# Moving the two residual additions of the fast path from the Vector engine into PSUM accumulation on TensorE, with ScalarE evacuating the results

A Trainium2 kernel in raw Bass, reviewed for correctness before it was run.

## The reference

~~~python
import numpy as np
import jax
import jax.numpy as jnp
def _softmax(x, axis=-1):
    return jax.nn.softmax(x, axis=axis)
def _gelu(x):
    return jax.nn.gelu(x, approximate=True)
def _silu(x):
    return jax.nn.silu(x)
def _sigmoid(x):
    return jax.nn.sigmoid(x)
def _layernorm(x, axis=-1, eps=1e-05):
    m = jnp.mean(x, axis=axis, keepdims=True)
    v = jnp.var(x, axis=axis, keepdims=True)
    return (x - m) / jnp.sqrt(v + eps)
def _scatter_add(tgt, idx, src, axis=0):
    return tgt.at[idx].add(src)
def _segment_sum(src, seg, n):
    return jax.ops.segment_sum(src, seg, n)
kernel_name = 'mk_adj_resnorm_d2_adj_r2_454210'
def setup_inputs(seed: int=0):
    np.random.seed(seed)
    _w = jnp.asarray
    def _rec_inputs():
        import jax
        import jax.numpy as jnp
        _gk = jax.random.key(seed)
        x = -0.0002928 + 1 * jax.random.normal(jax.random.fold_in(_gk, 1), (16, 512, 128), jnp.float32)
        _a = jax.random.bernoulli(jax.random.fold_in(_gk, 2), 0.03125, (16, 512, 512))
        _a = jnp.logical_or(_a, jnp.swapaxes(_a, -1, -2))
        _a = jnp.logical_or(_a, jnp.eye(512, dtype=bool))
        _af = _a.astype(jnp.float32)
        _af = _af * jax.random.uniform(jax.random.fold_in(_gk, 3), (16, 512, 512), jnp.float32, 0.05, 4.42607)
        adj = _af
        return (x, adj)
    x, adj = _rec_inputs()
    def _L0_gnn_setup():
        import math
        import jax, jax.numpy as jnp
        import numpy as np
        B, N, D, H = (32, 256, 128, 8)
        HD = D // H
        key = jax.random.key(seed)
        ks = jax.random.split(key, 9)
        h = jax.random.normal(ks[0], (B, N, D), dtype=jnp.float32)
        edge = jax.random.normal(ks[1], (B, N, N), dtype=jnp.float32)
        adj = jax.random.uniform(ks[2], (B, N, N)) < 0.5
        adj_mask = adj | jnp.eye(N, dtype=bool)[None]
        s = 1.0 / math.sqrt(D)
        W_q = jax.random.normal(ks[3], (D, D), dtype=jnp.float32) * s
        W_k = jax.random.normal(ks[4], (D, D), dtype=jnp.float32) * s
        W_v = jax.random.normal(ks[5], (D, D), dtype=jnp.float32) * s
        W_e = jax.random.normal(ks[6], (H, 1), dtype=jnp.float32)
        W_o = jax.random.normal(ks[7], (D, D), dtype=jnp.float32) * s
        return {'h': h, 'edge': edge, 'adj_mask': adj_mask, 'W_q': W_q, 'W_k': W_k, 'W_v': W_v, 'W_e': W_e, 'W_o': W_o}
    _L0_gnn_all = _L0_gnn_setup()
    _L0_gnn_in = {k: v for k, v in _L0_gnn_all.items() if k in ('W_q', 'W_k', 'W_v', 'W_e', 'W_o')}
    del _L0_gnn_all
    def _L1_gnn_setup():
        import jax, jax.numpy as jnp
        import numpy as np
        DIM = 128
        HEADS = 8
        BS = 8
        N = 512
        NEG = -1000000000.0
        key = jax.random.key(seed)
        ks = jax.random.split(key, 8)
        feats = jax.random.normal(ks[0], (BS, N, DIM), dtype=jnp.float32)
        adj_mat = (jax.random.uniform(ks[1], (BS, N, N)) < 0.1).astype(jnp.float32)
        s = 1.0 / np.sqrt(DIM)
        fc_w = jax.random.normal(ks[2], (DIM, DIM * HEADS), dtype=jnp.float32) * s
        fc_b = jnp.zeros((DIM * HEADS,), dtype=jnp.float32)
        q_w = jax.random.normal(ks[3], (DIM, 1), dtype=jnp.float32) * s
        q_b = jnp.zeros((1,), dtype=jnp.float32)
        k_w = jax.random.normal(ks[4], (DIM, 1), dtype=jnp.float32) * s
        k_b = jnp.zeros((1,), dtype=jnp.float32)
        fp_w = jax.random.normal(ks[5], (DIM * HEADS, DIM), dtype=jnp.float32) * (1.0 / np.sqrt(DIM * HEADS))
        fp_b = jnp.zeros((DIM,), dtype=jnp.float32)
        return {'feats': feats, 'adj_mat': adj_mat, 'fc_w': fc_w, 'fc_b': fc_b, 'q_w': q_w, 'q_b': q_b, 'k_w': k_w, 'k_b': k_b, 'fp_w': fp_w, 'fp_b': fp_b}
    _L1_gnn_all = _L1_gnn_setup()
    _L1_gnn_in = {k: v for k, v in _L1_gnn_all.items() if k in ('fc_w', 'fc_b', 'q_w', 'q_b', 'k_w', 'k_b', 'fp_w', 'fp_b')}
    del _L1_gnn_all
    return {'x': x, 'adj': adj, 'L0_gnn_W_q': _L0_gnn_in['W_q'], 'L0_gnn_W_k': _L0_gnn_in['W_k'], 'L0_gnn_W_v': _L0_gnn_in['W_v'], 'L0_gnn_W_e': _L0_gnn_in['W_e'], 'L0_gnn_W_o': _L0_gnn_in['W_o'], 'L1_gnn_fc_w': _L1_gnn_in['fc_w'], 'L1_gnn_fc_b': _L1_gnn_in['fc_b'], 'L1_gnn_q_w': _L1_gnn_in['q_w'], 'L1_gnn_q_b': _L1_gnn_in['q_b'], 'L1_gnn_k_w': _L1_gnn_in['k_w'], 'L1_gnn_k_b': _L1_gnn_in['k_b'], 'L1_gnn_fp_w': _L1_gnn_in['fp_w'], 'L1_gnn_fp_b': _L1_gnn_in['fp_b']}
def reference(x, adj, L0_gnn_W_q, L0_gnn_W_k, L0_gnn_W_v, L0_gnn_W_e, L0_gnn_W_o, L1_gnn_fc_w, L1_gnn_fc_b, L1_gnn_q_w, L1_gnn_q_b, L1_gnn_k_w, L1_gnn_k_b, L1_gnn_fp_w, L1_gnn_fp_b):
    import jax
    import jax.numpy as jnp
    def _L0_gnn_ref(h, edge, adj_mask, W_q, W_k, W_v, W_e, W_o):
        import math
        import jax, jax.numpy as jnp
        import numpy as np
        B, N, D, H = (32, 256, 128, 8)
        HD = D // H
        b, n, _ = h.shape
        q = (h @ W_q.T).reshape(b, n, H, HD).transpose(0, 2, 1, 3)
        k = (h @ W_k.T).reshape(b, n, H, HD).transpose(0, 2, 1, 3)
        v = (h @ W_v.T).reshape(b, n, H, HD).transpose(0, 2, 1, 3)
        edge_bias = jnp.einsum('bij,h->bhij', edge, W_e[:, 0])
        scores = jnp.einsum('bhid,bhjd->bhij', q, k) / math.sqrt(HD) + edge_bias
        scores = jnp.where(adj_mask[:, None], scores, -jnp.inf)
        attn = jax.nn.softmax(scores, axis=-1)
        out = jnp.einsum('bhij,bhjd->bhid', attn, v)
        out = out.transpose(0, 2, 1, 3).reshape(b, n, D)
        return out @ W_o.T
    def _L1_gnn_ref(feats, adj_mat, fc_w, fc_b, q_w, q_b, k_w, k_b, fp_w, fp_b):
        import jax, jax.numpy as jnp
        import numpy as np
        DIM = 128
        HEADS = 8
        BS = 8
        N = 512
        NEG = -1000000000.0
        bs, n, dim = feats.shape
        feat_proj = (feats @ fc_w + fc_b).reshape(bs, n, HEADS, dim).transpose(0, 2, 1, 3)
        q = feat_proj @ q_w + q_b
        k = feat_proj @ k_w + k_b
        logits = q + jnp.swapaxes(k, -1, -2)
        masked = logits + (1.0 - adj_mat[:, None]) * NEG
        masked = jax.nn.leaky_relu(masked, negative_slope=0.01)
        attn = jax.nn.softmax(masked, axis=-1)
        out = attn @ feat_proj
        out = out.transpose(0, 2, 1, 3).reshape(bs, n, HEADS * dim)
        out = out @ fp_w + fp_b + feats
        return jax.nn.sigmoid(out)
    x = _layernorm(x + _L0_gnn_ref(x, adj, adj, L0_gnn_W_q, L0_gnn_W_k, L0_gnn_W_v, L0_gnn_W_e, L0_gnn_W_o), axis=-1)
    x = _layernorm(x + _L1_gnn_ref(x, adj, L1_gnn_fc_w, L1_gnn_fc_b, L1_gnn_q_w, L1_gnn_q_b, L1_gnn_k_w, L1_gnn_k_b, L1_gnn_fp_w, L1_gnn_fp_b), axis=-1)
    return x
_drawn_inputs = setup_inputs
def setup_inputs(seed=0):
    import zlib
    import numpy as np
    out = dict(_drawn_inputs(seed))
    spreads = {'L1_gnn_fc_b': (0.0, 0.495), 'L1_gnn_fp_b': (0.0, 0.55)}
    factors = {}
    for name, (base, spread) in spreads.items():
        noise = np.random.default_rng([zlib.crc32(name.encode()), seed]).standard_normal(out[name].shape)
        drawn = base * np.exp(spread * noise) if base else spread * noise
        out[name] = jnp.asarray(drawn.astype(out[name].dtype))
    for name, factor in factors.items():
        out[name] = (out[name] * factor).astype(out[name].dtype)
    return out
~~~

## The kernel before

This version passed the check below.

Parts that the change does not touch are left out, as marked.

~~~python
import concourse.bass as bass
from concourse import mybir
from contextlib import ExitStack
def gnn_kernel(nc, x, adj, W_q, W_k, W_v, W_e, W_o, fc_w, fc_b, q_w, q_b, k_w, k_b, fp_w, fp_b, out):
    fp32 = mybir.dt.float32
    bf16 = mybir.dt.bfloat16
    i32 = mybir.dt.int32
    ALU = mybir.AluOpType
    ACT = mybir.ActivationFunctionType
    AX_X = mybir.AxisListType.X
    B, N, D = x.shape
    H = W_e.shape[0]
    HD = D // H
    P = 128
    NT = N // P
    HG = P // 32
    G = H // HG
    NEG = -1000000000.0
    MASKED = -3.0e38
    BIG = 1.0e30
    EPS = 1e-5
    ctx = ExitStack()
    with ctx:
        def sb(name, shape, dt=fp32):
            return ctx.enter_context(nc.sbuf_tensor(name, shape, dt))
        def sem(name):
            return ctx.enter_context(nc.semaphore(name))
        HALF = 2 * H
        PARTS = ((0, 0), (0, 1), (1, 0), (1, 1), (0, 2), (2, 0))
        KR = HD * len(PARTS)
        ident = sb("ident", [P, P])
        identb = sb("identb", [P, P], bf16)
        ones = sb("ones", [P, P])
# ... lines 34 to 38 left out
        wvT = sb("wvT", [P, P])
        woT = sb("woT", [P, P])
        wqTg = sb("wqTg", [P, G, P])
        wkTg = sb("wkTg", [P, G, P])
# ... lines 43 to 46 left out
        fpb = sb("fpb", [P, D])
        wf = sb("wf", [P, D])
        bf = sb("bf", [P, D])
        qw = sb("qw", [P, D])
# ... lines 51 to 69 left out
        X = sb("X", [P, NT, D])
        XR = sb("XR", [P, NT, D])
        A = [sb(f"A{i}", [P, NT, N]) for i in range(2)]
        AT = [sb(f"AT{i}", [P, 2, NT, N]) for i in range(2)]
        MT = sb("MT", [P, NT, N])
        QK = [sb(f"QK{i}", [P, 2, H, N], bf16) for i in range(2)]
        SPL = sb("SPL", [P, 2, 3, N], bf16)
        RES = sb("RES", [P, 2, N])
        V = [sb(f"V{i}", [P, NT, H, 32]) for i in range(2)]
        TE = [sb(f"TE{i}", [P, 2, N]) for i in range(4)]
        XT = sb("XT", [P, N])
        MX = [sb(f"MX{i}", [P, NT, 8]) for i in range(2)]
        OH = sb("OH", [P, NT, N], bf16)
        PT = [sb(f"PT{i}", [P, NT, N], bf16) for i in range(2)]
        OS = sb("OS", [P, G, N])
        RD = [sb(f"RD{i}", [P, G, NT, HG]) for i in range(2)]
        ON = sb("ON", [P, NT, H, HD])
        ONT = sb("ONT", [P, N])
        Y = sb("Y", [P, NT, D])
        ST = sb("ST", [P, NT, 6])
        MV = sb("MV", [P, 2, NT, 2])
        VAR = sb("VAR", [P, 2, NT])
        RS = sb("RS", [P, 2, NT])
        NM = sb("NM", [P, 2, NT])
        X1 = sb("X1", [P, NT, D])
        CS = sb("CS", [P, 3, NT, D], bf16)
        CR = sb("CR", [P, NT, D])
        XB = sb("XB", [P, NT, D])
        XH = sb("XH", [P, NT, D])
        GT = sb("GT", [P, N])
        Z = sb("Z", [P, NT, D])
        TH = sb("TH", [P, NT, D])
        U = sb("U", [P, NT, D])
        OUT = sb("OUT", [P, NT, D])
        CD = sb("CD", [P, 1])
        CK = [A[0][:, t, 0:B * NT * 2].rearrange("p (b t k) -> p b t k", t=NT, k=2) for t in range(4)]
        CR2 = A[1][:, 0, :].rearrange("p (b r) -> p b r", b=B)
        wq_rows, wk_rows, wv_rows, wo_rows = (A[1][:, 0, i * P:(i + 1) * P] for i in range(4))
        fcT = A[1][:, 1:3, :].rearrange("p t n -> p (t n)").rearrange("p (h d) -> p h d", h=H)
        fcB = AT[1][:, 0, 0:2, :].rearrange("p t n -> p (t n)").rearrange("p (h d) -> p h d", h=H)
        prod = AT[1][:, 1, 0:2, :].rearrange("p t n -> p (t n)").rearrange("p (h d) -> p h d", h=H)
        gx = X
        gadj = A[0]
        gbias = A[1]
        gxT = XT
        qkf = QK[0][:].rearrange("p a h n -> p (a h n)").bitcast(fp32)
# ... lines 116 to 121 left out
        gmax = sb("gmax", [P, 1])
        gp = TE[1][:, 0, :]
        gsum = sb("gsum", [P, 1])
        grec = sb("grec", [P, 1])
        gpT = CR
        go = sb("go", [P, D])
        goT = sb("goT", [P, P])
        gx1 = X1
        gy = OUT
        gfp = AT[0][:].rearrange("p a t n -> p (a t n)").rearrange("p (t n) -> p t n", t=NT)
        gkrow = AT[1][:].rearrange("p a t n -> p (a t) n")
        gprod = TE[2][:].rearrange("p a n -> p (a n)").rearrange("p (h d) -> p h d", h=H)
        gql = sb("gql", [P, NT, H])
        gkl = sb("gkl", [P, NT, H])
        gqc = sb("gqc", [P, H])
        gdiag = Z
        gln = sb("gln", [P, D])
        gst = sb("gst", [P, 8])
        gstat = ST
        gmv = sb("gmv", [P, NT, 2])
        gvar = sb("gvar", [P, NT])
        grstd = sb("grstd", [P, NT])
        gz = sb("gz", [P, D])
        scratch = nc.dram_tensor("qk_parts", (2, P, 2, 3, N), bf16, kind="Internal").ap()
        bank = [ctx.enter_context(nc.psum_tensor(f"bank{i}", [P, 512], fp32)) for i in range(8)]
        S_BANK, O_BANK, M_BANK = bank[0:4], bank[4:6], bank[6:8]
        s_w = sem("s_w")
        s_c = sem("s_c")
        s_wT_ps = sem("s_wT_ps")
        s_wT = sem("s_wT")
        s_fold_ps = sem("s_fold_ps")
# ... lines 153 to 163 left out
        a_in = sem("a_in")
        xr_in = sem("xr_in")
        spl_out = sem("spl_out")
        stack_in = sem("stack_in")
        out_st = sem("out_st")
        p_full = sem("p_full")
        p_act = sem("p_act")
        p_dve = sem("p_dve")
        p_pool = sem("p_pool")
        qk_ready = sem("qk_ready")
        biased = sem("biased")
        exped = sem("exped")
        pv_done = sem("pv_done")
        onehot = sem("onehot")
        maxed = sem("maxed")
        m_full = sem("m_full")
        m_act = sem("m_act")
        recip = sem("recip")
        normed = sem("normed")
        t_full = sem("t_full")
        t_act = sem("t_act")
        t_th = sem("t_th")
        t_y = sem("t_y")
        t_z = sem("t_z")
        t_u = sem("t_u")
        t_mv = sem("t_mv")
        t_rs = sem("t_rs")
        t_x1 = sem("t_x1")
        t_cs = sem("t_cs")
        t_xb = sem("t_xb")
        t_out = sem("t_out")
        g_in = sem("g_in")
        g_xT_ps = sem("g_xT_ps")
        g_xT = sem("g_xT")
        g_proj_ps = sem("g_proj_ps")
        g_proj = sem("g_proj")
        g_tile = sem("g_tile")
        g_score = [sem("g_score0")]
        g_max = [sem("g_max0"), sem("g_max1")]
# ... lines 203 to 224 left out
        WEIGHT_LOADS = 16
        nc.disable_value_cache = True
        signs = []
        def turn(eng, b):
# ... lines 229 to 231 left out
        def general_sync(sp):
            with sp.Fori(0, B) as b:
                needed, k = turn(sp, b)
                f = k + 1
                with sp.If(needed > 0):
# ... lines 237 to 239 left out
                    sp.dma_start(out[bass.ds(b, 1)].rearrange("o (t p) d -> p (o t) d", p=P), gy[:]).then_inc(g_out, 16)
        def general_scalar(act):
            with act.Fori(0, B) as b:
                needed, k = turn(act, b)
                f = k + 1
                with act.If(needed > 0):
                    for layer in (0, 1):
                        with act.Fori(0, NT) as it:
                            t = k * NT + it
                            for h in range(H):
                                r = t * H + h
                                act.wait_ge(g_max[layer], r + 1)
                                nc.scalar.activation(gp[:], gt2[:], ACT.Exp, bias=gmax[:, 0:1],
                                                     accum_out=gsum[:, 0:1]).then_inc(g_exp[layer], 1)
                            if layer:
                                act.wait_ge(g_z, t + 1)
                                nc.scalar.activation(gln[:], gz[:], ACT.Tanh, scale=0.5).then_inc(g_sig, 1)
        def layernorm(dve, dst, src, layer, f):
            for t in range(NT):
# ... lines 259 to 379 left out
        def general_tensor(pe):
            with pe.Fori(0, B) as b:
                needed, k = turn(pe, b)
                f = k + 1
                with pe.If(needed > 0):
# ... lines 385 to 395 left out
                    with pe.Fori(0, NT) as it:
# ... lines 397 to 399 left out
                        for h in range(H):
                            r = t * H + h
                            c = 32 * (h % HG)
                            mm(bank[0][:], gqt[c:c + 32, h // HG, :], gk[c:c + 32, h // HG, :]).then_inc(g_score[0], 1)
                            pe.wait_ge(g_exp[0], r + 1)
                            for j in range(NT):
                                last = nc.tensor.transpose(bank[2][:, j * P:(j + 1) * P], gp[:, j * P:(j + 1) * P], ident[:])
                            last.then_inc(g_pT_ps[0], 1)
                            pe.wait_ge(g_pT[0], r + 1)
                            for j in range(NT):
                                last = mm(bank[3][:, h * HD:(h + 1) * HD], gpT[:, j, :], gv[:, j, h * HD:(h + 1) * HD],
                                          j == 0, j == NT - 1)
                            last.then_inc(g_o_ps[0], 1)
                        pe.wait_ge(g_o[0], t + 1)
                        nc.tensor.transpose(bank[5][:, 0:P], go[:], ident[:]).then_inc(g_oT_ps[0], 1)
                        pe.wait_ge(g_oT[0], t + 1)
                        mm(bank[4][:, 0:D], goT[:], woT[:]).then_inc(g_y_ps[0], 1)
                    pe.wait_ge(g_x1, f)
                    for t in range(NT):
                        last = nc.tensor.transpose(bank[0][:, t * P:(t + 1) * P], gx1[:, t, :], ident[:])
                    last.then_inc(g_x1T_ps, 1)
                    pe.wait_ge(g_x1T, f)
                    for jt in range(NT):
                        if jt:
                            pe.wait_ge(g_fp, k * NT + jt)
                        for half in range(2):
                            cols = slice(half * 512, half * 512 + 512)
                            mm(bank[1 + half][:], gxT[:, jt * P:(jt + 1) * P], fcw[:, cols], True, False)
                            last = mm(bank[1 + half][:], ones[0:1, :], fcb[0:1, cols], False, True)
                        last.then_inc(g_fp_ps, 1)
                    for h in range(H):
                        pe.wait_ge(g_diag, k * H + h + 1)
                        if h:
                            pe.wait_ge(g_krow, k * H + h)
                        mm(bank[3][:], ones[:], gdiag[:].rearrange("p t n -> p (t n)")).then_inc(g_krow_ps, 1)
                    with pe.Fori(0, NT) as it:
                        t = k * NT + it
                        for h in range(H):
                            r = t * H + h
                            pe.wait_ge(g_exp[1], r + 1)
                            for j in range(NT):
                                last = nc.tensor.transpose(bank[2][:, j * P:(j + 1) * P], gp[:, j * P:(j + 1) * P], ident[:])
                            last.then_inc(g_pT_ps[1], 1)
                            pe.wait_ge(g_pT[1], r + 1)
                            for j in range(NT):
                                last = mm(bank[3][:, 0:D], gpT[:, j, :], gfp[:, j, h * D:(h + 1) * D], j == 0, j == NT - 1)
                            last.then_inc(g_o_ps[1], 1)
                            pe.wait_ge(g_o[1], r + 1)
                            nc.tensor.transpose(bank[5][:, 0:P], go[:], ident[:]).then_inc(g_oT_ps[1], 1)
                            pe.wait_ge(g_oT[1], r + 1)
                            last = mm(bank[4][:, 0:D], goT[:], fpw[:, h, :], h == 0, h == H - 1)
                        last.then_inc(g_y_ps[1], 1)
                    pe.wait_ge(g_out, f * 16)
# ... lines 453 to 465 left out
            @property
            def index(self):
                return bass.ds(self.base + self.off, 1)
        def bodies(eng, body):
            def peeled(m):
                body(Graph(m), m % 2, *(0 <= m + rel < B for rel in (1, 0, -1, -2)))
            for m in (-1, 0, 1):
                peeled(m)
            with eng.Fori(2, B - 3, 2) as n:
                even = Graph(n, 0, eng)
                body(even, 0, True, True, True, True)
                body(even.up(1), 1, True, True, True, True)
            for m in range(B - 2, B + 2):
                peeled(m)
        USES = (
            ("fold", 1, t_z, 0, 1, -2), ("xT", 0, p_act, 0, 8, 1), ("t2g1", 1, normed, 1, 2, -1), ("q", 0, p_dve, 0, 6, 1),
            ("k", 1, p_dve, 1, 6, 1), ("onT", 0, t_act, 1, 3, -1), ("v", 1, p_act, 3, 8, 1), ("wo", 0, t_y, 0, 1, -1),
            ("a0", 1, p_act, 4, 8, 1), ("a1", 0, p_act, 5, 8, 1), ("oh0", 1, m_act, 1, 3, 0), ("t2g0", 0, normed, 0, 2, 0),
            ("a2", 1, p_act, 6, 8, 1), ("oh1", 0, m_act, 2, 3, 0), ("a3", 1, p_act, 7, 8, 1), ("gather", 0, t_act, 2, 3, -1))
        NAMES = [u[0] for u in USES]
        def bank_free(pe, name, n):
            i = NAMES.index(name)
            for turn_back in (0, 1):
                first_back = i - 2 if turn_back == 0 else len(USES) - 1 - ((len(USES) - 1 - i) % 2)
                for back in range(first_back, -1, -2):
                    _, _, s, ev, per, rel = USES[back]
                    m = n.up(rel - turn_back)
                    if not m.static or 0 <= m.base + m.off < B:
                        pe.wait_ge(s, m.at(per, ev))
                        return
        def rows(src, m):
            src = src[m.index] if not m.static else src[m.base + m.off:m.base + m.off + 1]
            return src.rearrange("o (t p) d -> p (o t) d", p=P)
        def mbank(name):
            return M_BANK[USES[NAMES.index(name)][1]]
        def mm(o, l, r, start=True, stop=True):
            return nc.tensor.matmul(o, l, r, start=start, stop=stop)
        def fast_tensor(pe, n, p, nxt, main, bef, bef2):
            def scores(m, s, par):
# ... lines 505 to 507 left out
                for e in range(2):
                    c = 2 * hp + e
                    h = g * HG + c
                    if not (m.static and m.base + m.off == 0 and s < 2):
                        pe.wait_ge(biased, m.at(2 * HALF, 2 * (s - 2) + e))
                    mm(S_BANK[c][:], QK[par][0:KR, 1, h, jt * P:(jt + 1) * P], QK[par][0:KR, 0, h, :]).then_inc(qk_ready, 1)
            def values(m, quad, par):
                g, jt = quad // NT, quad % NT
# ... lines 516 to 522 left out
                last.then_inc(pv_done, 1)
            def shared(name, when=True):
                if when:
                    bank_free(pe, name, n)
                return when
            nx, pv, pv2 = n.up(1), n.up(-1), n.up(-2)
            for s in range(HALF):
                if main and s < HALF - 1:
                    scores(n, s + 1, p)
                if s == HALF - 1 and nxt:
                    scores(nx, 0, 1 - p)
                if bef and s == 1:
                    values(pv, 2 * NT - 1, 1 - p)
                if main and s >= 3 and s % 2:
                    values(n, (s - 3) // 2, p)
                if s == 1 and shared("fold", bef2):
                    pe.wait_ge(t_act, pv2.at(3, 2))
                    for t in range(NT):
                        last = mm(mbank("fold")[:, t * P:(t + 1) * P], GT[:, t * P:(t + 1) * P], wf[:])
                    last.then_inc(t_full, 1)
                if s == 2 and shared("xT", nxt):
                    pe.wait_ge(x_in, nx.at(1, 0, 16))
                    for t in range(NT):
                        last = nc.tensor.transpose(mbank("xT")[:, t * P:(t + 1) * P], X[:, t, :], ident[:])
                    last.then_inc(p_full, 1)
                if s == 3 and shared("t2g1", bef):
                    pe.wait_ge(t_act, pv.at(3, 0))
                    for t in range(NT):
                        last = nc.tensor.transpose(mbank("t2g1")[:, t * P:(t + 1) * P], OS[:, 1, t * P:(t + 1) * P], ident[:])
                    last.then_inc(t_full, 1)
                if s == 4 and nxt:
                    shared("q")
                    pe.wait_ge(p_act, nx.at(8, 0))
                    mm(mbank("q")[:], wqT[:], XT[:]).then_inc(p_full, 1)
                    shared("k")
                    mm(mbank("k")[:], wkT[:], XT[:]).then_inc(p_full, 1)
                if s == 5 and shared("onT", bef):
                    pe.wait_ge(normed, pv.at(2, 1))
                    for t in range(NT):
                        last = nc.tensor.transpose(mbank("onT")[:, t * P:(t + 1) * P],
                                                   ON[:, t, :, :].rearrange("p h d -> p (h d)"), ident[:])
                    last.then_inc(t_full, 1)
                if s == 6 and shared("v", nxt):
                    for t in range(NT):
                        last = mm(mbank("v")[:, t * P:(t + 1) * P], XT[:, t * P:(t + 1) * P], wvT[:])
                    last.then_inc(p_full, 1)
                if s == 7 and shared("wo", bef):
                    pe.wait_ge(t_act, pv.at(3, 1))
                    for t in range(NT):
                        last = mm(mbank("wo")[:, t * P:(t + 1) * P], ONT[:, t * P:(t + 1) * P], woT[:])
                    last.then_inc(t_full, 1)
                def adjT(j):
                    if shared(f"a{j}", nxt):
                        pe.wait_ge(a_in, nx.at(1, 0, 16))
                        for t in range(NT):
                            last = nc.tensor.transpose(mbank(f"a{j}")[:, t * P:(t + 1) * P],
                                                       A[1 - p][:, t, j * P:(j + 1) * P], ident[:])
                        last.then_inc(p_full, 1)
                def onehotT(k):
                    if shared(f"oh{k}", main):
                        pe.wait_ge(onehot, n.at(4, 3))
                        o = mbank(f"oh{k}")[:].bitcast(bf16)
                        for j in range(2):
                            for t in range(NT):
                                last = nc.tensor.transpose(o[:, j * N + t * P:j * N + (t + 1) * P],
# ... lines 588 to 595 left out
                if s == 11:
                    if shared("t2g0", main):
                        pe.wait_ge(m_act, n.at(3, 0))
                        for t in range(NT):
                            last = nc.tensor.transpose(mbank("t2g0")[:, t * P:(t + 1) * P], OS[:, 0, t * P:(t + 1) * P],
                                                       ident[:])
                        last.then_inc(m_full, 1)
                    adjT(2)
                if s == 12:
                    onehotT(1)
                if s == 13:
                    adjT(3)
                if s >= 13 and bef:
                    k = s - 13
                    if k == 0:
                        shared("gather")
                        pe.wait_ge(m_act, pv.at(3, 2))
                    pe.wait_ge(t_cs, pv.at(3, k))
                    for j in range(NT):
                        last = mm(mbank("gather")[:], CS[:, k, j, :], PT[1 - p][:, j, :], k == 0 and j == 0,
                                  k == 2 and j == NT - 1)
                    if k == 2:
                        last.then_inc(t_full, 1)
                if bef and not nxt and not main and s == 10:
                    pe.wait_ge(s_bad, 1)
                    mm(S_BANK[0][0:B, 0:1], checks[:], ones[:, 0:1]).then_inc(s_cnt_ps, 1)
                    pe.wait_ge(s_cnt, 1)
                    mm(S_BANK[1][0:1, 0:2 * B + 1], fcol[:], tri[:]).then_inc(s_ord_ps, 1)
        def fast_scalar(act, n, p, nxt, main, bef, bef2):
            nx, pv, pv2 = n.up(1), n.up(-1), n.up(-2)
            def take(per, sem_, ev, m, out_, in_, done):
                act.wait_ge(sem_, m.at(per, ev))
                nc.scalar.copy(out_, in_).then_inc(done, 1)
            for s in range(HALF):
                if main:
                    act.wait_ge(biased, n.at(2 * HALF, 2 * s + 1))
                    nc.scalar.activation(TE[s % 4][:], TE[s % 4][:], ACT.Exp).then_inc(exped, 1)
                if s == 2 and bef:
                    take(8, pv_done, 7, pv, OS[:, 1, :], O_BANK[1][:], t_act)
                if s == 2 and nxt:
                    take(8, p_full, 0, nx, XT[:], mbank("xT")[:], p_act)
                if s == 4 and nxt:
                    if not (n.static and n.base + n.off == -1):
                        act.wait_ge(spl_out, n.at(1, 0, 16))
                    take(8, p_full, 1, nx, SPL[:, 0, 0, :], mbank("q")[:], p_act)
                    take(8, p_full, 2, nx, SPL[:, 1, 0, :], mbank("k")[:], p_act)
                if s == 6 and bef:
                    take(5, t_full, 1, pv, ONT[:], mbank("onT")[:], t_act)
                if s == 7 and nxt:
                    act.wait_ge(p_full, nx.at(8, 3))
                    act.wait_ge(s_vones, 1)
                    nc.scalar.copy(V[1 - p][:, :, :, 0:HD].rearrange("p t h d -> p (t h) d"),
                                   mbank("v")[:].rearrange("p (h d) -> p h d", d=HD)).then_inc(p_act, 1)
                if s == 10 and main:
                    take(8, pv_done, 3, n, OS[:, 0, :], O_BANK[0][:], m_act)
                for j, when in enumerate((8, 9, 11, 13)):
                    if s == when and nxt:
                        take(8, p_full, 4 + j, nx, AT[1 - p][:, 0, j, :], mbank(f"a{j}")[:], p_act)
                for k, when in enumerate((10, 12)):
                    if s == when and main:
                        act.wait_ge(m_full, n.at(3, 2 * k))
                        nc.scalar.copy(PT[p][:, 2 * k:2 * k + 2, :].rearrange("p t n -> p (t n)"),
                                       mbank(f"oh{k}")[:].bitcast(bf16)).then_inc(m_act, 1)
                if s == 3 and bef2:
                    act.wait_ge(t_z, pv2.at(1, 0))
                    nc.scalar.activation(TH[:], Z[:], ACT.Tanh, scale=0.5).then_inc(t_th, 1)
                if s == 15 and bef:
                    take(5, t_full, 3, pv, GT[:], mbank("gather")[:], t_act)
        def which_need_general(dve):
            m2, b2, l2, w2 = CK
            dve.drain()
            nc.vector.tensor_scalar(m2, tops[:], -1.0, 1.0, ALU.mult, ALU.add)
            dve.drain()
            nc.vector.tensor_scalar(b2, m2, NEG, None, ALU.mult)
            dve.drain()
            nc.vector.tensor_scalar(w2, b2, 0.0, None, ALU.max)
            nc.vector.tensor_scalar(m2, b2, 0.0, None, ALU.min)
            dve.drain()
            nc.vector.tensor_scalar(l2, m2, 0.01, None, ALU.mult)
            nc.vector.tensor_tensor(b2, w2, m2, ALU.subtract)
            dve.drain()
# ... lines 677 to 705 left out
        def fast_vector(dve, n, p, nxt, main, bef, bef2):
            nx, pv, pv2 = n.up(1), n.up(-1), n.up(-2)
            def bias(s, e):
                g, jt, hp = s // (2 * NT), (s // 2) % NT, s % 2
# ... lines 710 to 722 left out
            def side(s, part):
                if main and s < NT and part == 0:
                    nc.vector.max(MX[p][:, s, :], A[p][:, s, :]).then_inc(maxed, 1)
                if main and s < NT and part == 1:
                    dve.wait_ge(maxed, n.at(4, s))
                    if s == 0 and not (n.static and n.base + n.off == 0):
                        dve.wait_ge(m_full, n.up(-1).at(3, 2))
                    nc.vector.tensor_scalar(OH[:, s, :], A[p][:, s, :], MX[p][:, s, 0:1], None, ALU.is_ge).then_inc(onehot, 1)
                def norm(g, m, full, ev, per, name, rd):
                    o = mbank(name)[:].rearrange("p (t h c) -> p t h c", t=NT, h=HG)
                    if part == 0:
                        dve.wait_ge(full, m.at(per, ev))
                        nc.vector.reciprocal(rd[:, g, :, :], o[:, :, :, HD]).then_inc(recip, 1)
                    else:
                        dve.wait_ge(recip, m.at(2, g))
                        nc.vector.tensor_tensor(
                            ON[:, :, g * HG:(g + 1) * HG, :], o[:, :, :, 0:HD],
                            rd[:, g, :, :].rearrange("p t (h o) -> p t h o", o=1).to_broadcast([P, NT, HG, HD]),
                            ALU.mult).then_inc(normed, 1)
                if s == 4 and bef:
                    norm(1, pv, t_full, 0, 5, "t2g1", RD[1 - p])
                if (s, part) == (5, 0) and bef:
                    nc.vector.tensor_copy(denoms[:, pv.index, :].rearrange("p o r -> p (o r)"),
                                          RD[1 - p][:].rearrange("p g t h -> p (g t h)"))
                if (s, part) == (4, 0) and main:
                    nc.vector.tensor_copy(tops[:, n.index, :, :].rearrange("p o t k -> p (o t) k"), MX[p][:, :, 0:2])
                if s == 12 and main:
                    norm(0, n, m_full, 1, 3, "t2g0", RD[p])
                if s == 5 and nxt:
                    dve.wait_ge(p_act, nx.at(8, 1 + part))
                    nc.vector.tensor_tensor(RES[:, part, :], mbank("qk"[part])[:], SPL[:, part, 0, :],
                                            ALU.subtract).then_inc(p_dve, 1)
                if bef and (s, part) == (8, 0):
                    dve.wait_ge(t_full, pv.at(5, 2))
                    dve.wait_ge(xr_in, pv.at(1, 0, 16))
                    nc.vector.tensor_tensor(Y[:].rearrange("p t d -> p (t d)"), mbank("wo")[:],
                                            XR[:].rearrange("p t d -> p (t d)"), ALU.add).then_inc(t_y, 1)
                for layer, src, m, made, stats_at, mean_at, when in (
                        (0, Y, pv, t_y, (8, 1), (9, 0), bef), (1, U, pv2, t_u, (5, 1), (6, 1), bef2)):
                    if when and (s, part) == stats_at:
                        dve.wait_ge(made, m.at(1, 0))
                        for t in range(NT):
                            nc.vector.bn_stats(ST[:, t, :], src[:, t, :])
                    if when and (s, part) == mean_at:
                        dve.drain()
                        for t in range(NT):
                            last = nc.vector.bn_aggr(MV[:, layer, t, :], ST[:, t, :])
                        last.then_inc(t_mv, 1)
                for j, when in enumerate(((9, 1), (10, 1), (12, 0), (14, 1))):
                    if nxt and (s, part) == when:
                        dve.wait_ge(p_act, nx.at(8, 4 + j))
                        nc.vector.tensor_scalar(MT[:, j, :], AT[1 - p][:, 0, j, :], 0.0, -BIG, ALU.is_equal,
                                                ALU.mult).then_inc(p_dve, 1)
                if bef2 and (s, part) == (2, 1):
                    dve.wait_ge(t_full, pv2.at(5, 4))
                    dve.wait_ge(t_xb, pv2.at(1, 0))
                    nc.vector.tensor_tensor(Z[:].rearrange("p t d -> p (t d)"), mbank("fold")[:],
                                            XB[:].rearrange("p t d -> p (t d)"), ALU.add).then_inc(t_z, 1)
                if bef2 and (s, part) == (5, 0):
                    dve.wait_ge(t_th, pv2.at(1, 0))
                    nc.vector.scalar_tensor_tensor(U[:].rearrange("p t d -> p (t d)"), TH[:].rearrange("p t d -> p (t d)"), 0.5,
                                                   XH[:].rearrange("p t d -> p (t d)"), ALU.mult, ALU.add).then_inc(t_u, 1)
            for s in range(HALF):
                for part in range(2):
                    if main:
                        bias(s, part)
                    side(s, part)
                    if bef and not nxt and not main and (s, part) == (9, 0):
                        which_need_general(dve)
        def fast_gpsimd(pool, n, p, nxt, main, bef, bef2):
            nx, pv, pv2 = n.up(1), n.up(-1), n.up(-2)
            G_ = nc.gpsimd
            def alone(m):
                if not m.static:
                    G_.tensor_tensor(CD[:], mhalf[:, 0:1], mhalf[:, 0:1], ALU.mult)
            flat = lambda m: m[:].rearrange("p t d -> p (t d)")
            if nxt:
                for a in range(2):
                    pool.wait_ge(p_dve, nx.at(6, a))
                    alone(n)
                    G_.tensor_scalar(SPL[:, a, 1, :], RES[:, a, :], 1.0, 0.0, ALU.mult, ALU.add)
                    pool.drain()
                    G_.tensor_tensor(SPL[:, a, 2, :], RES[:, a, :], SPL[:, a, 1, :], ALU.subtract).then_inc(p_pool, 1)
            def scale(layer, dst, src, done):
                pool.wait_ge(t_mv, (pv, pv2)[layer].at(2, layer))
                alone(n)
                G_.tensor_scalar(VAR[:, layer, :], MV[:, layer, :, 1], 1.0, EPS, ALU.mult, ALU.add)
# ... lines 810 to 817 left out
            def masked(j):
                if nxt:
                    pool.wait_ge(p_dve, nx.at(6, 2 + j))
                    G_.tensor_tensor(AT[1 - p][:, 1, j, :], AT[1 - p][:, 0, j, :], MT[:, j, :], ALU.subtract)
                    pool.drain()
                    G_.tensor_tensor(AT[1 - p][:, 0, j, :], AT[1 - p][:, 0, j, :], MT[:, j, :], ALU.add).then_inc(p_pool, 1)
            if bef2:
                scale(1, OUT, U, t_out)
                pool.wait_ge(t_out, pv2.at(1, 0))
                pool.dma_start(rows(out, pv2), OUT[:]).then_inc(out_st, 16)
            if bef:
                scale(0, X1, Y, t_x1)
                pool.drain()
                G_.tensor_scalar(flat(CS[:, 0]), flat(X1), 1.0, 0.0, ALU.mult, ALU.add).then_inc(t_cs, 1)
# ... lines 832 to 837 left out
            masked(0)
            if bef:
                G_.tensor_tensor(XB[:], X1[:], bf[:].rearrange("p (o d) -> p o d", o=1).to_broadcast([P, NT, D]), ALU.add)
                G_.tensor_scalar(flat(XH), flat(X1), 1.0, 0.5, ALU.mult, ALU.add).then_inc(t_xb, 1)
            for j in range(1, NT):
                masked(j)
            if bef2:
                pool.wait_ge(out_st, pv2.at(1, 0, 16))
        def fast_sync(sp, n, p, nxt, main, bef, bef2):
            nx, pv, pv2 = n.up(1), n.up(-1), n.up(-2)
            first = n.static and n.base + n.off == -1
            second = n.static and n.base + n.off == 0
            at = lambda m, *a: m.at(*a) if m.static else sp.snap(m.at(*a))
            pv_first = pv.static and pv.base + pv.off == 0
            if nxt:
                x_free = at(n, 8, 0)
                parts_made, parts_out = at(nx, 6, 1), at(nx, 1, 0, 16)
                if not first and not second:
                    onehots, scored = at(n.up(-1), 4, 3), at(n, 2 * HALF, 0)
            if bef and not pv_first:
                added = at(pv2, 1, 0)
            if nxt:
# ... lines 860 to 865 left out
            if bef:
                if not pv_first:
                    sp.wait_ge(t_y, added)
                sp.dma_start(XR[:], rows(x, pv)).then_inc(xr_in, 16)
            if nxt:
                sp.wait_ge(p_pool, parts_made)
# ... lines 872 to 900 left out
        def _(pool):
            pool.memset(ident[:], 0.0).then_inc(s_c, 1)
            pool.memset(tri[:, 0:2 * B], 0.0).then_inc(s_c, 1)
            pool.wait_ge(s_c, 2)
# ... lines 905 to 922 left out
        @block.scalar
        def _(act):
            act.wait_ge(s_const, 1)
            bodies(act, lambda *a: fast_scalar(act, *a))
            where_needed(act, general_scalar)
# ... lines 928 to 992 left out
        def _(pe):
# ... lines 994 to 997 left out
            for h in range(H):
                nc.tensor.transpose(bank[1 + h // 4][:, (h % 4) * P:(h % 4 + 1) * P], fcw[:, h * D:(h + 1) * D], ident[:])
            nc.tensor.transpose(bank[3][:, 0:H], fcb8[:], ident[0:H, 0:H]).then_inc(s_wT_ps, 1)
            pe.wait_ge(s_fold_in, 1)
            for h in range(H):
                mm(bank[4][:, 0:D], fcT[:, h, :], fpw[:, h, :], h == 0, h == H - 1)
            for h in range(H):
                mm(bank[5][:, 0:D], fcB[:, h, :], fpw[:, h, :], h == 0, h == H - 1)
            mm(bank[6][:, 0:4 * H], ones[:], nsq[:]).then_inc(s_fold_ps, 1)
            pe.wait_ge(s_const, 1)
            bodies(pe, lambda *a: fast_tensor(pe, *a))
            where_needed(pe, general_tensor)
_INS = ['x', 'adj', 'L0_gnn_W_q', 'L0_gnn_W_k', 'L0_gnn_W_v', 'L0_gnn_W_e', 'L0_gnn_W_o', 'L1_gnn_fc_w', 'L1_gnn_fc_b',
        'L1_gnn_q_w', 'L1_gnn_q_b', 'L1_gnn_k_w', 'L1_gnn_k_b', 'L1_gnn_fp_w', 'L1_gnn_fp_b']
def kernel(**inputs):
# ... lines 1013 to 1018 left out
    for name in _INS:
        a = _np.ascontiguousarray(inputs[name])
        arrays[f"in_{name}_dram"] = a
        args.append(nc.dram_tensor(f"in_{name}_dram", a.shape, _mybir.dt.from_np(a.dtype), kind="ExternalInput").ap())
    o = nc.dram_tensor("out_0_dram", inputs["x"].shape, _mybir.dt.float32, kind="ExternalOutput").ap()
# ... lines 1024 to 1027 left out
~~~

## The change

The fast path adds two residuals to matmul results: the input `XR` to the layer-0 output projection, and the biased `XB` to the layer-1 folded projection. The change does both additions on TensorE, where an identity matmul opens the PSUM group and the projection accumulates on top. ScalarE then copies `Y` out of PSUM and takes the tanh straight from the `fold` bank, so the buffer `Z` and semaphore `t_z` go away. This takes two PSUM-source additions off the Vector engine and lets `U` be computed one step earlier.

~~~diff
--- before.py
+++ after.py
@@ -96,9 +96,8 @@
         CR = sb("CR", [P, NT, D])
         XB = sb("XB", [P, NT, D])
         XH = sb("XH", [P, NT, D])
         GT = sb("GT", [P, N])
-        Z = sb("Z", [P, NT, D])
         TH = sb("TH", [P, NT, D])
         U = sb("U", [P, NT, D])
         OUT = sb("OUT", [P, NT, D])
         CD = sb("CD", [P, 1])
@@ -133,9 +132,9 @@
         gprod = TE[2][:].rearrange("p a n -> p (a n)").rearrange("p (h d) -> p h d", h=H)
         gql = sb("gql", [P, NT, H])
         gkl = sb("gkl", [P, NT, H])
         gqc = sb("gqc", [P, H])
-        gdiag = Z
+        gdiag = U
         gln = sb("gln", [P, D])
         gst = sb("gst", [P, 8])
         gstat = ST
         gmv = sb("gmv", [P, NT, 2])
@@ -183,9 +182,8 @@
         t_full = sem("t_full")
         t_act = sem("t_act")
         t_th = sem("t_th")
         t_y = sem("t_y")
-        t_z = sem("t_z")
         t_u = sem("t_u")
         t_mv = sem("t_mv")
         t_rs = sem("t_rs")
         t_x1 = sem("t_x1")
@@ -477,9 +475,9 @@
                 body(even.up(1), 1, True, True, True, True)
             for m in range(B - 2, B + 2):
                 peeled(m)
         USES = (
-            ("fold", 1, t_z, 0, 1, -2), ("xT", 0, p_act, 0, 8, 1), ("t2g1", 1, normed, 1, 2, -1), ("q", 0, p_dve, 0, 6, 1),
+            ("fold", 1, t_th, 0, 1, -2), ("xT", 0, p_act, 0, 8, 1), ("t2g1", 1, normed, 1, 2, -1), ("q", 0, p_dve, 0, 6, 1),
             ("k", 1, p_dve, 1, 6, 1), ("onT", 0, t_act, 1, 3, -1), ("v", 1, p_act, 3, 8, 1), ("wo", 0, t_y, 0, 1, -1),
             ("a0", 1, p_act, 4, 8, 1), ("a1", 0, p_act, 5, 8, 1), ("oh0", 1, m_act, 1, 3, 0), ("t2g0", 0, normed, 0, 2, 0),
             ("a2", 1, p_act, 6, 8, 1), ("oh1", 0, m_act, 2, 3, 0), ("a3", 1, p_act, 7, 8, 1), ("gather", 0, t_act, 2, 3, -1))
         NAMES = [u[0] for u in USES]
@@ -535,11 +533,13 @@
                     values(pv, 2 * NT - 1, 1 - p)
                 if main and s >= 3 and s % 2:
                     values(n, (s - 3) // 2, p)
                 if s == 1 and shared("fold", bef2):
+                    pe.wait_ge(t_xb, pv2.at(1, 0))
+                    mm(mbank("fold")[:], ident[:], XB[:].rearrange("p t d -> p (t d)"), True, False)
                     pe.wait_ge(t_act, pv2.at(3, 2))
                     for t in range(NT):
-                        last = mm(mbank("fold")[:, t * P:(t + 1) * P], GT[:, t * P:(t + 1) * P], wf[:])
+                        last = mm(mbank("fold")[:, t * P:(t + 1) * P], GT[:, t * P:(t + 1) * P], wf[:], False, t == NT - 1)
                     last.then_inc(t_full, 1)
                 if s == 2 and shared("xT", nxt):
                     pe.wait_ge(x_in, nx.at(1, 0, 16))
                     for t in range(NT):
@@ -566,11 +566,13 @@
                     for t in range(NT):
                         last = mm(mbank("v")[:, t * P:(t + 1) * P], XT[:, t * P:(t + 1) * P], wvT[:])
                     last.then_inc(p_full, 1)
                 if s == 7 and shared("wo", bef):
+                    pe.wait_ge(xr_in, pv.at(1, 0, 16))
+                    mm(mbank("wo")[:], ident[:], XR[:].rearrange("p t d -> p (t d)"), True, False)
                     pe.wait_ge(t_act, pv.at(3, 1))
                     for t in range(NT):
-                        last = mm(mbank("wo")[:, t * P:(t + 1) * P], ONT[:, t * P:(t + 1) * P], woT[:])
+                        last = mm(mbank("wo")[:, t * P:(t + 1) * P], ONT[:, t * P:(t + 1) * P], woT[:], False, t == NT - 1)
                     last.then_inc(t_full, 1)
                 def adjT(j):
                     if shared(f"a{j}", nxt):
                         pe.wait_ge(a_in, nx.at(1, 0, 16))
@@ -655,11 +657,14 @@
                     if s == when and main:
                         act.wait_ge(m_full, n.at(3, 2 * k))
                         nc.scalar.copy(PT[p][:, 2 * k:2 * k + 2, :].rearrange("p t n -> p (t n)"),
                                        mbank(f"oh{k}")[:].bitcast(bf16)).then_inc(m_act, 1)
-                if s == 3 and bef2:
-                    act.wait_ge(t_z, pv2.at(1, 0))
-                    nc.scalar.activation(TH[:], Z[:], ACT.Tanh, scale=0.5).then_inc(t_th, 1)
+                if s == 2 and bef2:
+                    act.wait_ge(t_full, pv2.at(5, 4))
+                    nc.scalar.activation(TH[:].rearrange("p t d -> p (t d)"), mbank("fold")[:], ACT.Tanh,
+                                         scale=0.5).then_inc(t_th, 1)
+                if s == 7 and bef:
+                    take(5, t_full, 2, pv, Y[:].rearrange("p t d -> p (t d)"), mbank("wo")[:], t_y)
                 if s == 15 and bef:
                     take(5, t_full, 3, pv, GT[:], mbank("gather")[:], t_act)
         def which_need_general(dve):
             m2, b2, l2, w2 = CK
@@ -751,13 +756,8 @@
                 if s == 5 and nxt:
                     dve.wait_ge(p_act, nx.at(8, 1 + part))
                     nc.vector.tensor_tensor(RES[:, part, :], mbank("qk"[part])[:], SPL[:, part, 0, :],
                                             ALU.subtract).then_inc(p_dve, 1)
-                if bef and (s, part) == (8, 0):
-                    dve.wait_ge(t_full, pv.at(5, 2))
-                    dve.wait_ge(xr_in, pv.at(1, 0, 16))
-                    nc.vector.tensor_tensor(Y[:].rearrange("p t d -> p (t d)"), mbank("wo")[:],
-                                            XR[:].rearrange("p t d -> p (t d)"), ALU.add).then_inc(t_y, 1)
                 for layer, src, m, made, stats_at, mean_at, when in (
                         (0, Y, pv, t_y, (8, 1), (9, 0), bef), (1, U, pv2, t_u, (5, 1), (6, 1), bef2)):
                     if when and (s, part) == stats_at:
                         dve.wait_ge(made, m.at(1, 0))
@@ -772,14 +772,9 @@
                     if nxt and (s, part) == when:
                         dve.wait_ge(p_act, nx.at(8, 4 + j))
                         nc.vector.tensor_scalar(MT[:, j, :], AT[1 - p][:, 0, j, :], 0.0, -BIG, ALU.is_equal,
                                                 ALU.mult).then_inc(p_dve, 1)
-                if bef2 and (s, part) == (2, 1):
-                    dve.wait_ge(t_full, pv2.at(5, 4))
-                    dve.wait_ge(t_xb, pv2.at(1, 0))
-                    nc.vector.tensor_tensor(Z[:].rearrange("p t d -> p (t d)"), mbank("fold")[:],
-                                            XB[:].rearrange("p t d -> p (t d)"), ALU.add).then_inc(t_z, 1)
-                if bef2 and (s, part) == (5, 0):
+                if bef2 and (s, part) == (4, 0):
                     dve.wait_ge(t_th, pv2.at(1, 0))
                     nc.vector.scalar_tensor_tensor(U[:].rearrange("p t d -> p (t d)"), TH[:].rearrange("p t d -> p (t d)"), 0.5,
                                                    XH[:].rearrange("p t d -> p (t d)"), ALU.mult, ALU.add).then_inc(t_u, 1)
             for s in range(HALF):
~~~

## The check

The check is the build for the chip, then a run in the instruction-level simulator with its race detector on. The run must end, and the outputs must be finite and agree with the reference within bounds. The ways it can end:

A. it passes
B. a data race: two accesses to the same memory (SBUF, PSUM or DRAM) that nothing orders, a PSUM bank conflict among them
C. a semaphore race: a wait that different increments can meet, or an increment or clear that is not ordered with a wait and can change what the wait sees
D. deadlock or hang: instructions wait on each other for ever, whether the build finds the cycle, the simulator stops, or the run times out
E. NaN or inf turns up in an output or on the way
F. wrong values: finite, but they differ from the reference by more than the check allows
G. a read of memory that was never written or still holds another tile's data, or an access out of bounds
H. the build refuses the kernel: no space, an operand or instruction that the hardware rules do not allow, or a check of the builder such as low-precision accumulation
I. the chip stops the program with an error

## The review, before the run

**PSUM groups.** This is the place that deserves the least trust.
- `mm(mbank("wo")[:], ident[:], XR..., True, False)` writes all 512 fp32 columns on 128 partitions, which is one full bank. It therefore sets every written-bit the later matmuls need.
- The four projection matmuls use `start=False` on 128-column slices and add to it. `fold` has the same shape. No other matmul into either bank comes between.
- Only the slice with `t == NT - 1` carries `stop`. The Trainium skill's PSUM page says the stop flag has no effect on hardware and that the bits are cleared per bank and quadrant. A checker that closed groups column by column could object.
- fp32 with 512 moving columns is already used by `q`.

**Bank reuse.**
- `fold` (bank 1) is read only by the tanh. The next user, `t2g1`, waits `t_th` for `pv2` through the edited `USES` row.
- `wo` (bank 0) is read only by the ScalarE copy. The next user is `a1`, or `t2g0` or `gather` at the edges, and it waits `t_y` for `pv`.
- At n=B, `gather` steps back over invalid uses 13, 11 and 9 to `wo`, as it should.

**Counts.**
- `t_full` is still five per graph: t2g1, onT, wo, gather, then fold in the next body. ScalarE waits `pv2.at(5, 4)` and `pv.at(5, 2)`.
- For graph 0 these are 5 and 3, reached at n=2, s=1 and n=1, s=7.
- `t_y` and `t_th` each rise once per graph, from ScalarE only.

**XR.** TensorE waits `xr_in`. The next load waits `t_y` for the earlier graph, which follows the bank copy and so the matmul that read XR.

**XB and XH.**
- Pool raises `t_xb` after both writes. TensorE waits it directly.
- Vector now reaches XH through t_xb → PE → `t_full` → ScalarE → `t_th`.
- Pool overwrites both only after `t_mv` for `pv2` layer 1, which follows `U`, hence the tanh and the XB matmul.
- Such chains already exist.

**Y.** ScalarE writes it at s=7. Pool's earlier read in `scale(0, X1, Y, ...)` precedes `t_xb`, which TensorE waits before `fold`. ScalarE waits that `fold` at s=2. Vector's statistics wait `t_y`.

**TH.** The write moves to s=2. Vector's previous read is at (4,0) of the preceding body, and ScalarE has since waited later `biased` counts. At n=B+1, where the preceding body has no `main`, the order runs U → `t_mv` → Pool → `t_xb` → PE → `t_full` → ScalarE.

**U, MV and RES.** Pool's previous reads of U and MV precede `t_xb`, which the `t_th` wait at (4,0) covers. That wait comes before the RES writes at s=5 and the MV writes at (6,1) and (9,0). The removed Vector wait at (2,1) therefore leaves nothing uncovered.

**Deadlock.**
- TensorE at s=1 waits `t_xb` and `t_act` for `pv2`. Both come from the previous body; Pool needs only that body's (9,1) mask before XB.
- TensorE issues `scores(n, 2)` before the fold, so ScalarE's exp(2) can run and tanh follows. TensorE's `t2g1` at s=3 then proceeds.
- At s=7 TensorE needs XR. The sync engine's conditions include `p_full` of n, the previous one-hots, a first-step count of n, and `t_y` of `pv2`. All are met before s=7.
- Vector at (8,1) waits `t_y`. That needs TensorE and ScalarE only through s=7, which depend on biases up to step 7.

**Numerics.** An identity product in fp32 reproduces XR and XB, and the operands are finite. `0.5*tanh(0.5 z) + X1 + 0.5` is unchanged.

**General path.** `gdiag = U` replaces `Z`. Pool's last read of U precedes the final store of OUT, which this path must already respect because `gy = OUT`. The general Vector code is not shown. The branch runs only when a row's top two adjacency values nearly tie, or a layer-0 check fails.

**Names.** No shown line still uses `Z` or `t_z`.

Chances: A 87%, B 4%, C 1%, D 3%, E 1%, F 2%, G 1%, H 1%, I 0%.

Forecast: A

## The result

The version failed with a data race.

~~~text
RaceCondition: Single-core race (core 0)
WRITE(ST) without proper synchronization with prior op READ(ST) which is DVE instruction #1144, but this WRITE is only synchronized with DVE instructions through #1143.
Prior Instruction I-4374 : DVE BNStatsAggregate out=[dt.float32@MV_set+8:[[16, 128], [1, 2]]] in=[dt.float32@ST_set:[[24, 128], [1, 6]]] 
Current Instruction I-4379 : DVE BNStats wait:S[t_y]>=16 out=[dt.float32@ST_set:[[24, 128], [1, 6]]] in=[dt.float32@Y_set:[[512, 128], [1, 128]]] 
~~~

## The repair

A later version passed the same check. Against the failing version:

~~~diff
--- before.py
+++ after.py
@@ -80,19 +80,19 @@
         XT = sb("XT", [P, N])
         MX = [sb(f"MX{i}", [P, NT, 8]) for i in range(2)]
         OH = sb("OH", [P, NT, N], bf16)
         PT = [sb(f"PT{i}", [P, NT, N], bf16) for i in range(2)]
         OS = sb("OS", [P, G, N])
         RD = [sb(f"RD{i}", [P, G, NT, HG]) for i in range(2)]
         ON = sb("ON", [P, NT, H, HD])
         ONT = sb("ONT", [P, N])
         Y = sb("Y", [P, NT, D])
-        ST = sb("ST", [P, NT, 6])
+        ST = sb("ST", [P, 2, NT, 6])
         MV = sb("MV", [P, 2, NT, 2])
         VAR = sb("VAR", [P, 2, NT])
         RS = sb("RS", [P, 2, NT])
         NM = sb("NM", [P, 2, NT])
         X1 = sb("X1", [P, NT, D])
         CS = sb("CS", [P, 3, NT, D], bf16)
         CR = sb("CR", [P, NT, D])
         XB = sb("XB", [P, NT, D])
         XH = sb("XH", [P, NT, D])
@@ -130,19 +130,19 @@
         gfp = AT[0][:].rearrange("p a t n -> p (a t n)").rearrange("p (t n) -> p t n", t=NT)
         gkrow = AT[1][:].rearrange("p a t n -> p (a t) n")
         gprod = TE[2][:].rearrange("p a n -> p (a n)").rearrange("p (h d) -> p h d", h=H)
         gql = sb("gql", [P, NT, H])
         gkl = sb("gkl", [P, NT, H])
         gqc = sb("gqc", [P, H])
         gdiag = U
         gln = sb("gln", [P, D])
         gst = sb("gst", [P, 8])
-        gstat = ST
+        gstat = ST[:, 0]
         gmv = sb("gmv", [P, NT, 2])
         gvar = sb("gvar", [P, NT])
         grstd = sb("grstd", [P, NT])
         gz = sb("gz", [P, D])
         scratch = nc.dram_tensor("qk_parts", (2, P, 2, 3, N), bf16, kind="Internal").ap()
         bank = [ctx.enter_context(nc.psum_tensor(f"bank{i}", [P, 512], fp32)) for i in range(8)]
         S_BANK, O_BANK, M_BANK = bank[0:4], bank[4:6], bank[6:8]
         s_w = sem("s_w")
         s_c = sem("s_c")
@@ -756,23 +756,23 @@
                 if s == 5 and nxt:
                     dve.wait_ge(p_act, nx.at(8, 1 + part))
                     nc.vector.tensor_tensor(RES[:, part, :], mbank("qk"[part])[:], SPL[:, part, 0, :],
                                             ALU.subtract).then_inc(p_dve, 1)
                 for layer, src, m, made, stats_at, mean_at, when in (
                         (0, Y, pv, t_y, (8, 1), (9, 0), bef), (1, U, pv2, t_u, (5, 1), (6, 1), bef2)):
                     if when and (s, part) == stats_at:
                         dve.wait_ge(made, m.at(1, 0))
                         for t in range(NT):
-                            nc.vector.bn_stats(ST[:, t, :], src[:, t, :])
+                            nc.vector.bn_stats(ST[:, layer, t, :], src[:, t, :])
                     if when and (s, part) == mean_at:
                         dve.drain()
                         for t in range(NT):
-                            last = nc.vector.bn_aggr(MV[:, layer, t, :], ST[:, t, :])
+                            last = nc.vector.bn_aggr(MV[:, layer, t, :], ST[:, layer, t, :])
                         last.then_inc(t_mv, 1)
                 for j, when in enumerate(((9, 1), (10, 1), (12, 0), (14, 1))):
                     if nxt and (s, part) == when:
                         dve.wait_ge(p_act, nx.at(8, 4 + j))
                         nc.vector.tensor_scalar(MT[:, j, :], AT[1 - p][:, 0, j, :], 0.0, -BIG, ALU.is_equal,
                                                 ALU.mult).then_inc(p_dve, 1)
                 if bef2 and (s, part) == (4, 0):
                     dve.wait_ge(t_th, pv2.at(1, 0))
                     nc.vector.scalar_tensor_tensor(U[:].rearrange("p t d -> p (t d)"), TH[:].rearrange("p t d -> p (t d)"), 0.5,
~~~

## Which parts matter

Each of these was run through the same check:

- only the part of the repair at lines 89 to 89 (from `ST = sb("ST", [P, NT, 6])`) of the failing version: was refused by the build ("AssertionError: bn_stats output free size must be 6, got 24 /   line 469, in peeled: body(Graph(m), m % 2, *(0 <= m + rel < B for rel in (1, 0, -1, -2))) /   line 985, in <lambda>: bodies(dve, lambda *a: fast_vector(dve, *a))")
- only the part of the repair at lines 139 to 139 (from `gstat = ST`) of the failing version: was refused by the build ("IndexError: too many indices for AP: access pattern is 2-dimensional, but 3 were indexed /   line 986, in _: where_needed(dve, general_vector) /   line 710, in where_needed: general(eng)")
- only the part of the repair at lines 765 to 765 (from `nc.vector.bn_stats(ST[:, t, :], src[:, t, :])`) of the failing version: was refused by the build ("IndexError: too many indices for AP: access pattern is 3-dimensional, but 4 were indexed /   line 469, in peeled: body(Graph(m), m % 2, *(0 <= m + rel < B for rel in (1, 0, -1, -2))) /   line 985, in <lambda>: bodies(dve, lambda *a: fast_vector(dve, *a))")
- only the part of the repair at lines 769 to 769 (from `last = nc.vector.bn_aggr(MV[:, layer, t, :], ST[:, t, :])`) of the failing version: was refused by the build ("IndexError: too many indices for AP: access pattern is 3-dimensional, but 4 were indexed /   line 469, in peeled: body(Graph(m), m % 2, *(0 <= m + rel < B for rel in (1, 0, -1, -2))) /   line 985, in <lambda>: bodies(dve, lambda *a: fast_vector(dve, *a))")
- the repair without its part at lines 89 to 89 (from `ST = sb("ST", [P, NT, 6])`) of the failing version: was refused by the build ("IndexError: too many indices for AP: access pattern is 3-dimensional, but 4 were indexed /   line 469, in peeled: body(Graph(m), m % 2, *(0 <= m + rel < B for rel in (1, 0, -1, -2))) /   line 985, in <lambda>: bodies(dve, lambda *a: fast_vector(dve, *a))")
- the repair without its part at lines 139 to 139 (from `gstat = ST`) of the failing version: was refused by the build ("AssertionError: bn_stats output free size must be 6, got 24 /   line 986, in _: where_needed(dve, general_vector) /   line 710, in where_needed: general(eng)")

## Why

**The shared buffer.** `ST` is one buffer, `ST = sb("ST", [P, NT, 6])`, used by both layer norms of a body. Vector writes it for layer 1 at step (5,1) and reads it with `bn_aggr` at (6,1). It writes it again for layer 0 at (8,1) and reads that at (9,0). The write at (8,1) must come after the read at (6,1). Both are on Vector, and the checker asks for an explicit ordering there.

**What ordered them before.** At (8,0) Vector itself did the `Y` addition and raised `t_y`. At (8,1) it waited `dve.wait_ge(made, m.at(1, 0))` with `made` = `t_y`. That was a wait on Vector's own later instruction. It also showed that everything Vector had queued before the addition, the four aggregates included, was finished.

The change deletes the addition and raises `t_y` from ScalarE: `take(5, t_full, 2, pv, ..., mbank("wo")[:], t_y)`. The wait line is untouched and still orders the read of `Y`. By itself it no longer shows that Vector's own recent work is finished.

**Why only one body trips.** In a body with `main`, ScalarE waits `biased` at `2 * s + 1` before its step-7 copy. The bias steps of s=7 come after the aggregates in Vector's order. So `t_y` still reaches back past them. The increment of `biased` lies in lines left out, so this part is inferred.

With B = 16, the peeled body m = 16 has `main` and `nxt` false, while `bef` and `bef2` are true. ScalarE then waits no `biased`. The `t_y` chain (`wo` ← `onT` ← `normed`) reaches Vector's instructions only as far as step 4.

**The message.**
- The wait value 16 is `pv` = graph 15, hence body 16.
- The prior read has `ST` at offset 0, so t = 0, and `MV_set+8`. `MV` is `[P, 2, NT, 2]`, so element 8 is layer 1.
- The read is therefore the layer-1 aggregate for t = 0 at (6,1), instruction #1144.
- Synchronization ends at #1143. That fits the `dve.drain()` placed just before the aggregates, with nothing ordered after it.
- The opposite reuse is ordered. Layer-1 statistics wait `t_u`, which Vector itself raises at (4,0), after the previous body's layer-0 aggregates.

**The repair.** `ST` becomes `[P, 2, NT, 6]`, and both `bn_stats` and `bn_aggr` index it by `layer`. The write at (8,1) now goes to slab 0, and the aggregate at (6,1) reads slab 1. Slab 0's previous reader is the layer-0 aggregate of the preceding body, which the drain at (6,1) covers. Slab 1's previous reader is covered by the `t_u` wait.

This cures the hazard, because the bytes no longer overlap. It does not restore the lost ordering. `gstat = ST[:, 0]` only keeps the general path's shape.

The part runs do not separate causes. Each single line, and the repair without the `ST` line or without the `gstat` line, was refused by the build over shapes. The four edits are one change. A smaller alternative is a `dve.drain()` before the layer-0 `bn_stats` (not run).

**Not named.** The PSUM accumulation, the move of `U` and the `gdiag` alias do not appear in the message. The repair leaves them as they are, and the repaired version passed the check. Whether that run entered the general path, where `gdiag` is used, is not shown.

## On a chip

Probably no harm, but nothing shown proves it: the Trainium skill's PSUM page describes VectorE's queue as strict FIFO, and three more aggregates sit between the flagged read and the write that overwrites it. The Trainium skill's VectorE page measures stale data for a same-engine read after a write, not for a write after a read, so the evidence does not rule harm out.

## The review in hindsight

The review chose A and gave B 4%. It never names `ST`.

The step that fell short is "Vector's statistics wait `t_y`." The sentence is true, but as an ordering the wait was checked only as protection for reading `Y`. The review had just written that `t_y` and `t_th` rise "from ScalarE only", yet it did not ask what the old `t_y`, raised by Vector itself, had covered besides `Y`. "The removed Vector wait at (2,1) therefore leaves nothing uncovered" examines the other removed block. The one at (8,0) got no such pass.

The printed loop over `(0, Y, pv, t_y, (8, 1), (9, 0), bef), (1, U, pv2, t_u, (5, 1), (6, 1), bef2)` shows both layers using `ST[:, t, :]`, with layer 1's read just before layer 0's write. The review traced the body without `main` at n=B+1 for `TH`. The same trace at n=B for `ST` finds no `biased` wait on ScalarE, and so no order.

## What to carry to other kernels

When a producer moves off the consumer's own engine, the consumer's wait on its semaphore no longer proves by itself that the consumer's own earlier instructions are finished. List every scratch buffer that the consuming engine reuses around that wait, not only the data the semaphore names. Then trace the prologue and epilogue bodies separately, because an ordering that holds through other traffic in the steady loop can be missing where that traffic is switched off. Giving each use its own slab removes the dependence between the two uses; each slab's own reuse in a later body must still be checked for an order.
